# Four-layer graph neural network: attention, convolution, edge messages, gated steps

A Trainium2 kernel in Tile, and a series of changes to it. Each change is traced through the code, then its result is given.

The kernel first sorts the graph's edges into fixed-size groups through DRAM tiles such as `rec_d`, so that later layers gather and scatter with one-hot matmuls on TensorE into PSUM. Each layer normalises the residual `x` into `h` with `pre_norm`, forms its sums or messages, and later adds its result to the node state. ScalarE and VectorE move PSUM results to SBUF, often as a rounded part and a remainder made by `split2`, and DMAs carry tables such as `p2_d` and `q2_d` through DRAM. Edges that do not fit their group are handled in blocks under `tc.If(n_over > 0)`. Tile tracks every tile access, places the semaphores and gives out the slots, and the layer-two edge loop runs under `tc.manual_schedule()`.

## The inputs

The reference program's inputs, by name, type and shape:

~~~text
x: float32 [6250, 64]
src: int32 [206250]
dst: int32 [206250]
edge_attr_64: float32 [206250, 64]
edge_type_4: int32 [206250]
L0_gnn_qk_w: float32 [64, 64]
L0_gnn_qk_b: float32 [64]
L0_gnn_v_w: float32 [64, 64]
L0_gnn_v_b: float32 [64]
L0_gnn_o_w: float32 [64, 64]
L0_gnn_o_b: float32 [64]
L0_gnn_ln_g: float32 [64]
L0_gnn_ln_b: float32 [64]
L1_gnn_weight: float32 [64, 64]
L1_gnn_bias: float32 [64]
L2_gnn_W1_f: float32 [192, 128]
L2_gnn_b1_f: float32 [128]
L2_gnn_W2_f: float32 [128, 128]
L2_gnn_b2_f: float32 [128]
L2_gnn_W1_r: float32 [192, 128]
L2_gnn_b1_r: float32 [128]
L2_gnn_W2_r: float32 [128, 128]
L2_gnn_b2_r: float32 [128]
L2_gnn_Wn1: float32 [192, 128]
L2_gnn_bn1: float32 [128]
L2_gnn_Wn2: float32 [128, 64]
L2_gnn_bn2: float32 [64]
L3_gnn_W: float32 [4, 64, 64]
L3_gnn_b: float32 [4, 64]
L3_gnn_w_ih: float32 [192, 64]
L3_gnn_w_hh: float32 [192, 64]
L3_gnn_b_ih: float32 [192]
L3_gnn_b_hh: float32 [192]
~~~

## The kernel

This version passes the check below. Parts that the changes do not touch are left out, as marked.

~~~python
from contextlib import ExitStack
import concourse.bass as bass
import concourse.tile as tile
from concourse import mybir
from concourse.bass import ds
from concourse._compat import with_exitstack
F32 = mybir.dt.float32
F32R = mybir.dt.float32r
F16 = mybir.dt.float16
BF16 = mybir.dt.bfloat16
U8 = mybir.dt.uint8
U16 = mybir.dt.uint16
I32 = mybir.dt.int32
AF = mybir.ActivationFunctionType
OP = mybir.AluOpType
AX = mybir.AxisListType
P = 128
D = 64
K = 4
STEPS = 4
LN_EPS = 1e-5
class Plan:
# ... lines 23 to 39 left out
def gnn_stack(ctx: ExitStack, tc: tile.TileContext, pl: Plan, a: dict, out: bass.AP):
    nc = tc.nc
    NB, NC, NG, GB, W = pl.NB, pl.NC, pl.NG, pl.GB, pl.W
    EC, G = pl.EC, pl.G
    RF = 6
    RW = RF + D
    MSG = 2 * D
    PSUM = bass.MemoryType.PSUM
    halves = [(o, min(512, W - o)) for o in range(0, W, 512)]
    const = ctx.enter_context(tc.tile_pool(name="const", bufs=1))
    dram = ctx.enter_context(tc.tile_pool(name="dram", bufs=1, space=bass.MemoryType.DRAM))
    iota = const.tile([P, P], F32, name="iota")
    nc.gpsimd.iota(iota, pattern=[[1, P]], base=0, channel_multiplier=0,
                   allow_small_or_imprecise_dtypes=True)
    pcol = const.tile([P, 1], F32, name="pcol")
    nc.gpsimd.iota(pcol, pattern=[[0, 1]], base=0, channel_multiplier=1,
                   allow_small_or_imprecise_dtypes=True)
    ident = const.tile([P, P], F32, name="ident")
    nc.vector.tensor_scalar(ident, iota, pcol, None, op0=OP.is_equal)
    ones = const.tile([P, P], F32, name="ones")
    nc.vector.memset(ones, 1.0)
    eps = const.tile([P, 1], F32, name="eps")
    nc.vector.memset(eps, LN_EPS)
    HP = P // 2
    iota4 = const.tile([P, K * HP], F16, name="iota4")
    nc.gpsimd.iota(iota4, pattern=[[1, K * HP]], base=0, channel_multiplier=0,
                   allow_small_or_imprecise_dtypes=True)
    def load_w(name, pool=const):
        t = pool.tile(list(a[name].shape), F32, name="c_" + name)
        nc.scalar.dma_start(t, a[name])
        return t
    def load_row(name):
        t = const.tile([P, a[name].shape[1]], F32, name="c_" + name)
        nc.scalar.dma_start(t, a[name].to_broadcast([P, a[name].shape[1]]))
        return t
    x = const.tile([P, NB, D], F32, name="x")
    nc.sync.dma_start(x, a["x"].rearrange("(b p) d -> p b d", p=P))
    h = const.tile([P, NB, D], F32, name="h")
    deg2 = const.tile([P, NB, 2], F32, name="deg2")
    rec_d = dram.tile([pl.NSLOT + pl.EP, RW], F32, name="rec_d")
    rec_v = rec_d[: pl.NSLOT, :].rearrange("(t p j) r -> t p j r", p=P, j=GB)
    lid_d = dram.tile([2, NG * NC * GB, P], F16, name="lid_d")
    ak_d = [dram.tile([NB, P, K * W], U8, name=f"ak{g}_d") for g in range(NG)]
    ovl_d = dram.tile([2 * pl.EP, 8], I32, name="ovl_d")
    tab0_d = dram.tile([pl.NP, 2 * D], F32, name="tab0_d")
    tab1_d = dram.tile([pl.NP, D], F32, name="tab1_d")
    tab3_d = dram.tile([pl.NP, K * D], F32, name="tab3_d")
    p2_d = dram.tile([NB, P, 8 * D], F32R, name="p2_d")
    q_d = dram.tile([P, 2, pl.NP], F32R, name="q_d")
    v_d = dram.tile([P, NB, D], F32, name="v_d")
    e_d = dram.tile([NG * NB, P, W], F32, name="e_d")
    def normalize(dst, src_t, pool):
        s = pool.tile([P, NB], F32, name="ln_s")
        nc.vector.tensor_reduce(s, src_t, axis=AX.X, op=OP.add)
        m = pool.tile([P, NB], F32, name="ln_m")
        nc.vector.tensor_scalar(m, s, 1.0 / D, None, op0=OP.mult)
        nc.vector.tensor_tensor(dst, src_t, m[:, :, None].to_broadcast([P, NB, D]), op=OP.subtract)
        sq = pool.tile([P, NB, D], F32, name="ln_sq", bufs=1)
        nc.vector.tensor_tensor(sq, dst, dst, op=OP.mult)
        v = pool.tile([P, NB], F32, name="ln_v")
        nc.vector.tensor_reduce(v, sq, axis=AX.X, op=OP.add)
        sd = pool.tile([P, NB], F32, name="ln_sd")
        nc.scalar.activation(sd, v, AF.Sqrt, bias=eps, scale=1.0 / D)
        r = pool.tile([P, NB], F32, name="ln_r")
        nc.vector.reciprocal(r, sd)
        nc.vector.tensor_tensor(dst, dst, r[:, :, None].to_broadcast([P, NB, D]), op=OP.mult)
    def pre_norm(pool):
        normalize(h, x, pool)
        nc.vector.tensor_scalar(h, h, 0.0, None, op0=OP.max)
    def transpose_nodes(src_t, pool, psum):
        w = src_t.shape[2]
        dst = pool.tile([w + 1, pl.NP], F32, name="hT", bufs=1)
        nc.vector.memset(dst[w : w + 1, :], 1.0)
        for b0 in range(0, NB, 4):
            n = min(4, NB - b0)
            pt = psum.tile([w, 4 * P], F32, name="pt")
            for b in range(n):
                nc.tensor.transpose(pt[:, b * P : (b + 1) * P], src_t[:, b0 + b, :], ident)
            nc.scalar.copy(dst[:w, b0 * P : (b0 + n) * P], pt[:, : n * P])
        return dst
    def project(lhs, w, store, psum):
        kk, m = w.shape
        per = max(1, 512 // m)
        for b0 in range(0, NB, per):
            n = min(per, NB - b0)
            pp = psum.tile([P, per, m], F32, name="pp")
            for b in range(n):
                nc.tensor.matmul(pp[:, b, :], lhs[:kk, (b0 + b) * P : (b0 + b + 1) * P], w,
                                 start=True, stop=True)
            store(b0, n, pp)
    def table_store(tab, pool, m):
        v = tab.rearrange("(b p) m -> p b m", p=P)
        def store(b0, n, pp):
            t = pool.tile([P, pp.shape[1], m], F32, name="ts")
            nc.vector.tensor_copy(t[:, :n, :], pp[:, :n, :])
            nc.sync.dma_start(v[:, b0 : b0 + n, :], t[:, :n, :])
        return store
    def gather(g, tab, idx):
        nc.gpsimd.indirect_dma_start(out=g, out_offset=None, in_=tab,
                                     in_offset=bass.IndirectOffsetOnAxis(ap=idx, axis=0))
    def split2(hi, lo, src_t):
        nc.scalar.copy(hi, src_t)
        nc.vector.tensor_tensor(lo, src_t, hi.bitcast(F32), op=OP.subtract)
    with ExitStack() as st:
        sp = st.enter_context(tc.tile_pool(name="sort", bufs=1))
        s2 = st.enter_context(ExitStack())
        row_d = dram.tile([2, EC, P], F16, name="row_d")
        cf = sp.tile([P, EC, RF], F16, name="cf")
        nc.vector.memset(cf[:, :, 4], 1.0)
        bd = sp.tile([P, EC], F16, name="bd")
        bs = sp.tile([P, EC], F16, name="bs")
        base = sp.tile([P, EC], F32, name="base")
        key = sp.tile([P, EC], F32, name="key")
        over = sp.tile([P, EC], F16, name="over")
        iot_b = sp.tile([P, NB], F32, name="iot_b")
        nc.vector.tensor_copy(iot_b, iota[:, :NB])
        earlier = sp.tile([P, P], F32, name="earlier")
        nc.vector.tensor_scalar(earlier, iota, pcol, None, op0=OP.is_lt)
        minus = sp.tile([NB, NB], F16, name="minus")
        nc.vector.tensor_scalar(minus, ident[:NB, :NB], -1.0, None, op0=OP.mult)
        with tc.tile_pool(name="prep", bufs=1) as pp:
            keys = {}
            for n in ("dst", "src", "ety"):
                keys[n] = pp.tile([P, EC], I32, name="k_" + n)
                nc.sync.dma_start(keys[n], a[n])
            many = max(f for f in (1, 2) if NC % f == 0)
            fill = sp.tile([P, many * GB, RW], F32, name="fill")
# ... lines 167 to 174 left out
            ti = pp.tile([P, EC], I32, name="ti")
            bf = pp.tile([P, EC], F32, name="bf")
# ... lines 177 to 191 left out
            with tc.tile_pool(name="rowps", bufs=2, space=PSUM) as ps:
                for c0 in range(0, EC, P):
                    n = min(P, EC - c0)
                    pt = ps.tile([P, 2, P], F32, name="pt")
                    nc.tensor.transpose(pt[:n, 0, :], key[:, c0 : c0 + n], ident)
                    nc.tensor.transpose(pt[:n, 1, :], bf[:, c0 : c0 + n], ident)
                    rt = pp.tile([P, 2, P], F16, name="rt", bufs=3)
                    nc.vector.tensor_copy(rt[:n], pt[:n])
                    nc.sync.dma_start(row_d[:, c0 : c0 + n, :].rearrange("k t e -> t k e"), rt[:n])
            grp = pp.tile([P, EC], F32, name="grp")
# ... lines 202 to 206 left out
        kt = sp.tile([P, pl.NP], F32R, name="kt")
        w0 = load_w("w0", sp)
        w0q = sp.tile([D + 1, 2 * D], F32, name="w0q")
        nc.vector.tensor_copy(w0q[:, :D], w0[:, :D])
        nc.vector.tensor_copy(w0q[:, D:], w0[:, :D])
        hTs = [sp.tile([D + 1, 512], F32, name=f"hT{k}") for k in range(2)]
        for t in hTs:
            nc.vector.memset(t[D:, :], 1.0)
        with tc.tile_pool(name="l0i", bufs=1) as wk:
            pre_norm(wk)
        sw = s2.enter_context(tc.tile_pool(name="sortw", bufs=3))
        ps = s2.enter_context(tc.tile_pool(name="sortps", bufs=2, space=PSUM))
        def one_hot(b, w, nm, bufs):
            o = sw.tile([P, w, NB], BF16, name=nm, bufs=bufs)
            nc.vector.tensor_tensor(o, b[:, :, None].to_broadcast([P, w, NB]),
                                    iot_b[:, None, :].to_broadcast([P, w, NB]), op=OP.is_equal)
            return o
        y0 = sp.tile([NB, NB], F16, name="y0")
        nc.vector.memset(y0, float(2 * P))
        tables = {}
        def count(i):
# ... lines 228 to 230 left out
            pc = ps.tile([NB, G, NB], F32, name="pc")
# ... lines 232 to 241 left out
            y = sw.tile([NB, G, NB], F16, name="y")
# ... lines 243 to 245 left out
        aside = sp.tile([P, G], F32, name="aside")
        nc.gpsimd.iota(aside, pattern=[[1, G]], base=pl.NSLOT, channel_multiplier=EC,
                       allow_small_or_imprecise_dtypes=True)
        def load(i):
            gs = slice(i * G, (i + 1) * G)
            kr = sw.tile([P, G, P], F16, name="kr", bufs=4)
            nc.sync.dma_start(kr, row_d[0:1, gs, :].to_broadcast([P, G, P]))
            br = sw.tile([NB, G, P], F16, name="br", bufs=4)
            nc.sync.dma_start(br, row_d[1:2, gs, :].to_broadcast([NB, G, P]))
            rec = sw.tile([P, G, RW], F32, name="rec", bufs=9)
            nc.sync.dma_start(rec[:, :, RF:], a["ea"][:, gs, :])
            return kr, br, rec
        def room_of(i, br):
            y = tables[i][2]
            dt = sw.tile([NB, G, P], F16, name="dt", bufs=2)
            nc.vector.tensor_scalar(dt, br, pcol[:NB], None, op0=OP.is_equal)
            pr = ps.tile([P, G, NB], F32, name="pr")
            for t in range(G):
                nc.tensor.matmul(pr[:, t, :], dt[:, t, :], y[:, t, :], start=True, stop=True)
            return pr
        def settle(i, kr, rec, pr):
            c0 = i * G
            gs = slice(c0, c0 + G)
            at = sw.tile([P, G, NB], F32, name="at", bufs=2)
            nc.vector.tensor_tensor(at, pr, tables[i][1], op=OP.mult)
            r = sw.tile([P, G], F32, name="rank")
            nc.vector.tensor_reduce(r, at, axis=AX.X, op=OP.add)
            wi = sw.tile([P, G], F32, name="wi")
            for t in range(G):
                eq = sw.tile([P, P], F16, name="eq")
# ... lines 276 to 278 left out
            pf = sw.tile([P, G], F32, name="pf")
            nc.vector.scalar_tensor_tensor(pf, r, -float(GB), base[:, gs], op0=OP.mult, op1=OP.add)
            t1 = sw.tile([P, G], F32, name="t1")
# ... lines 282 to 284 left out
            room = sw.tile([P, G], F32, name="room")
# ... lines 286 to 291 left out
            pos = sw.tile([P, G], I32, name="pos", bufs=10)
# ... lines 293 to 300 left out
        def projected():
            for k, n0 in enumerate(range(0, pl.NP, 512)):
# ... lines 303 to 306 left out
                pt = ps.tile([P, 1024], F32, name="pst")
# ... lines 308 to 313 left out
                pv = ps.tile([P, 1024], F32, name="pst")
# ... lines 315 to 317 left out
                q2 = sw.tile([P, 2, 512], F32R, name="q2", bufs=2)
# ... lines 319 to 322 left out
                tv = sw.tile([P, 4, D], F32, name="tv", bufs=2)
# ... lines 324 to 326 left out
        def queries(g):
            qs = sw.tile([P, 2, W], F32R, name="qs", bufs=1)
            nc.sync.dma_start(qs.bitcast(F32), q_d[:, :, g * W : (g + 1) * W].bitcast(F32))
            return qs
        def scores(c, qs):
            pt = ps.tile([P, 1024], F32, name="pst")
            for k in range(2):
                for o, n in halves:
                    nc.tensor.matmul(pt[:, o : o + n], kt[:, c * P : (c + 1) * P], qs[:, k, o : o + n],
                                     start=k == 0, stop=k == 1)
            return pt
        def weights(t, pt):
            e = sw.tile([P, W], F32, name="e")
            nc.vector.tensor_scalar(e, pt[:, :W], 5.0 * D**0.5, -5.0 * D**0.5, op0=OP.min, op1=OP.max)
            nc.scalar.activation(e, e, AF.Exp, scale=1.0 / D**0.5)
            nc.scalar.dma_start(e_d[t], e)
# ... lines 343 to 381 left out
        ET = mybir.EngineType
# ... lines 383 to 385 left out
        ps = st.enter_context(tc.tile_pool(name="listps", bufs=1, space=PSUM))
        over_d = dram.tile([P, EC], F16, name="over_d")
        nc.vector.scalar_tensor_tensor(over, bd, float(NB), over, op0=OP.is_lt, op1=OP.mult)
        nc.sync.dma_start(over_d, over)
        oc = sp.tile([P, 1], F32, name="oc")
        nc.vector.tensor_reduce(oc, over, axis=AX.X, op=OP.add)
        pn = ps.tile([1, 1], F32, name="pn", bufs=1)
        nc.tensor.matmul(pn, oc, ones[:, 0:1], start=True, stop=True)
        ni = const.tile([1, 2], I32, name="ni")
        nf = sp.tile([1, 1], F32, name="nf")
# ... lines 396 to 400 left out
    def beyond(name, w, message, by=4):
        acc = dram.tile([pl.NP + P, w], F32, name="acc_" + name)
        with ExitStack() as st:
            op = st.enter_context(tc.tile_pool(name="o1" + name, bufs=1))
            wk = st.enter_context(tc.tile_pool(name="ow" + name, bufs=1))
            ps = st.enter_context(tc.tile_pool(name="op" + name, bufs=1, space=PSUM))
            z = op.tile([P, w], F32, name="z")
# ... lines 408 to 410 left out
            with tc.For_i(0, n_list, 1) as i:
                li = wk.tile([P, 8], I32, name="li")
                nc.sync.dma_start(li, ovl_d[ds(i * P, P), :])
                msg = wk.tile([P, w], F32, name="msg")
                message(wk, ps, li, msg)
                lf = wk.tile([P, 1], F32, name="lf")
                nc.vector.tensor_copy(lf, li[:, by : by + 1])
                lb = wk.tile([P, P], F32, name="lb")
                nc.vector.tensor_scalar(lb, ones, lf, None, op0=OP.mult)
                pb = ps.tile([P, 512], F32, name="pb")
                pt = pb[:, :P]
                nc.tensor.transpose(pt, lb, ident)
                same = wk.tile([P, P], F32, name="same")
# ... lines 424 to 426 left out
                old = wk.tile([P, w], F32, name="old")
# ... lines 428 to 433 left out
    def add_transposed(accT, acc, w):
        with tc.tile_pool(name="atw", bufs=2) as wk, tc.tile_pool(name="atp", bufs=2, space=PSUM) as ps:
            for b in range(NB):
                t = wk.tile([P, w], F32, name="t")
                nc.sync.dma_start(t, acc[b * P : (b + 1) * P, :w])
                pt = ps.tile([w, P], F32, name="ptt")
                nc.tensor.transpose(pt, t, ident)
                sl = accT[0:w, b * P : (b + 1) * P]
                nc.vector.tensor_tensor(sl, sl, pt, op=OP.add)
    l0 = ExitStack()
    lp = l0.enter_context(tc.tile_pool(name="l0", bufs=1))
    ve = lp.tile([P, NB, D + 1], F32, name="ve")
    nc.sync.dma_start(ve[:, :, :D], v_d)
    nc.vector.memset(ve[:, :, D:], 1.0)
    ot = lp.tile([D + 1, pl.NP], F32, name="ot")
    with ExitStack() as st:
        wk = st.enter_context(tc.tile_pool(name="bw", bufs=2))
        gp = st.enter_context(tc.tile_pool(name="bg", bufs=2))
        ps = st.enter_context(tc.tile_pool(name="bps", bufs=3, space=PSUM))
        even = gp.tile([P, 1], F32, name="even", bufs=1)
        pint = gp.tile([P, 1], I32, name="pint", bufs=1)
# ... lines 455 to 459 left out
        def load(g, c):
            r = wk.tile([P, GB, RW], F32, name="r", bufs=4)
            nc.sync.dma_start(r, rec_v[g * NC + c])
            e = None
            if c < NB:
                e = wk.tile([P, W], F32, name="e", bufs=4)
                nc.sync.dma_start(e, e_d[g * NB + c])
            return r, e
        K3 = (K - 1) * HP
        def spread(n):
            te = wk.tile([P, GB, HP], F16, name="te", bufs=4)
            nc.scalar.copy(te, ahead[n][0][:, :, 2:3].to_broadcast([P, GB, HP]))
            return te
        def hots_of(r, te, ci, fl, pool, b):
            nc.gpsimd.tensor_copy(fl[:, ci * GB : (ci + 1) * GB, :], r[:, :, 0:2])
            vv = pool.tile([P, GB, 2], F16, name="vv" + b)
            nc.gpsimd.tensor_copy(vv, r[:, :, 4:6])
            s1 = pool.tile([P, GB, P], F16, name="s1" + b)
            kd = pool.tile([P, GB, K * HP], F16, name="kd" + b)
# ... lines 479 to 488 left out
        def counts(g, c, extra, hots, pdg):
            s1, kd, vv = hots
            ak = wk.tile([P, K, W], U8, name="ak", bufs=3)
            ak2 = ak.rearrange("p k w -> p (k w)").bitcast(U16).rearrange("p (k w) -> p k w", k=K)
            for j in range(GB):
                own = g * GB + j == c
                if j % 2 == 0:
                    pa2 = ps.tile([P, 2, K, HP], F32, name="pa")
# ... lines 497 to 509 left out
        def degrees(g, pdg):
            sd = wk.tile([2, GB, HP, 2], F32, name="sd")
            nc.vector.tensor_copy(sd, pdg[:, :, :, None].to_broadcast([2, GB, HP, 2]))
            pt = ps.tile([P, GB, 2], F32, name="plt", bufs=1)
            for j in range(GB):
                nc.tensor.transpose(pt[:, j, :], sd[:, j].rearrange("k q t -> k (q t)"), ident[:2, :2])
            both = wk.tile([P, GB, 2], F32, name="both")
            nc.vector.tensor_copy(both, pt)
            odd = wk.tile([P, GB], F32, name="odd")
            nc.vector.tensor_tensor(odd, both[:, :, 1], both[:, :, 0], op=OP.subtract)
            nc.vector.tensor_scalar(odd, odd, 1.0 / 255.0, None, op0=OP.mult)
            rest = wk.tile([P, GB], F32, name="rest")
            nc.vector.scalar_tensor_tensor(rest, odd, -2.0, both[:, :, 0], op0=OP.mult, op1=OP.add)
            nc.vector.scalar_tensor_tensor(deg2[:, g * GB : (g + 1) * GB, 0], rest, even, odd, op0=OP.mult, op1=OP.add)
        def places(g, fl):
            for t0 in range(0, NC * GB, P):
                n = min(P, NC * GB - t0)
                lt = wk.tile([P, 2, P], F16, name="lt")
                for f in range(2):
                    pt = ps.tile([P, P], F32, name="plt", bufs=1)
                    nc.tensor.transpose(pt[:n], fl[:, t0 : t0 + n, f], ident)
                    nc.vector.tensor_copy(lt[:n, f, :], pt[:n])
                r0 = g * NC * GB + t0
                nc.sync.dma_start(lid_d[:, r0 : r0 + n, :].rearrange("f t e -> t f e"), lt[:n])
# ... lines 534 to 537 left out
        for n, (g, c) in enumerate(blocks):
# ... lines 539 to 542 left out
            if c == NB:
                fl = gp.tile([P, NC * GB, 2], F32, name="fl")
                extra = hots_of(r, te, NB, fl, gp, "x")
                po = ps.tile([P, 1024], F32, name="po", bufs=1)
                pdg = ps.tile([2, GB, HP], F32, name="pdg", bufs=1)
# ... lines 548 to 559 left out
            def attend(c=c, e=e, po=po):
                for o, w in halves:
                    nc.tensor.matmul(po[: D + 1, o : o + w], ve[:, c, :], e[:, o : o + w],
                                     start=(c == 0), stop=(c == NB - 1), skip_group_check=True)
# ... lines 564 to 570 left out
    with ExitStack() as st:
        ps = st.enter_context(tc.tile_pool(name="overps", bufs=1, space=PSUM))
        n_over = nc.values_load(ni[0:1, 0:1], min_val=0, max_val=pl.EP)
        n_list = nc.values_load(ni[0:1, 1:2], min_val=0, max_val=EC)
        with tc.If(n_over > 0):
            with tc.tile_pool(name="list", bufs=1) as op:
                lf = op.tile([P, 8], I32, name="lf")
# ... lines 578 to 581 left out
                over_h = op.tile([P, EC], F16, name="over_h")
                nc.sync.dma_start(over_h, over_d)
                over = op.tile([P, EC], F32, name="over")
                nc.vector.tensor_copy(over, over_h)
                pos = op.tile([P, EC], F32, name="pos")
                tot = op.tile([P, EC], F32, name="tot")
                for c0 in range(0, EC, 512):
                    n = min(512, EC - c0)
                    pq = ps.tile([P, 512], F32, name="pq", bufs=1)
# ... lines 591 to 595 left out
                later = op.tile([P, P], F32, name="later")
                nc.vector.tensor_scalar(later, iota, pcol, None, op0=OP.is_gt)
                for c0 in range(0, EC, 512):
                    n = min(512, EC - c0)
                    pq = ps.tile([P, 512], F32, name="pq", bufs=1)
                    nc.tensor.matmul(pq[:, :n], later, over[:, c0 : c0 + n], start=True, stop=True)
                    nc.vector.tensor_tensor(pos[:, c0 : c0 + n], pos[:, c0 : c0 + n], pq[:, :n], op=OP.add)
                trash = op.tile([P, EC], F32, name="trash")
# ... lines 604 to 608 left out
                lrec = op.tile([P, EC, 8], I32, name="lrec")
                nc.vector.memset(lrec, 0)
                keys = {}
                for n in ("dst", "src", "ety"):
                    keys[n] = op.tile([P, EC], I32, name="k_" + n)
# ... lines 614 to 619 left out
                with tc.For_i(0, EC, 1) as i:
                    pi = op.tile([P, 1], I32, name="pi")
                    nc.vector.tensor_copy(pi, pos[:, ds(i, 1)])
                    lr = op.tile([P, 1, 8], I32, name="lr")
# ... lines 624 to 626 left out
    with l0 as st:
        wox = lp.tile([D + 1, D + 1], F32, name="wox")
# ... lines 629 to 631 left out
        bo = lp.tile([P, D], F32, name="bo")
# ... lines 633 to 635 left out
        with tc.If(n_over > 0):
            with tc.tile_pool(name="l0o", bufs=2) as wk, tc.tile_pool(name="l0ops", bufs=2, space=PSUM) as ps:
# ... lines 638 to 640 left out
            def attend(wk, ps, li, msg):
                gs = wk.tile([P, 2 * D], F32, name="gs")
                gather(gs, tab0_d, li[:, 0:1])
                gd = wk.tile([P, 2 * D], F32, name="gd")
                gather(gd, tab0_d, li[:, 1:2])
                pr = wk.tile([P, D], F32, name="pr")
                nc.vector.tensor_tensor(pr, gs[:, :D], gd[:, :D], op=OP.mult)
                sc = wk.tile([P, 1], F32, name="sc")
# ... lines 649 to 655 left out
            with tc.tile_pool(name="l0d", bufs=1) as wk:
                da = wk.tile([P, NB, 1], F32, name="da")
                nc.sync.dma_start(da, acc.rearrange("(b p) w -> p b w", p=P)[:, :NB, D + 1 :])
                nc.vector.tensor_tensor(deg2[:, :, 0:1], deg2[:, :, 0:1], da, op=OP.add)
        wk = st.enter_context(tc.tile_pool(name="l0n", bufs=2))
        ps = st.enter_context(tc.tile_pool(name="l0nps", bufs=2, space=PSUM))
        def store_o(b0, n, pp):
            den = wk.tile([P, 7, 1], F32, name="den")
            nc.vector.tensor_scalar(den[:, :n], pp[:, :n, D:], 1e-30, None, op0=OP.max)
            nc.vector.reciprocal(den[:, :n], den[:, :n])
            y = wk.tile([P, 7, D], F32, name="yo")
            nc.vector.tensor_tensor(y[:, :n], pp[:, :n, :D], den[:, :n].to_broadcast([P, n, D]), op=OP.mult)
            nc.vector.tensor_tensor(h[:, b0 : b0 + n, :], h[:, b0 : b0 + n, :], y[:, :n], op=OP.add)
# ... lines 669 to 676 left out
    def widen(pool, src_t):
        m = pool.tile([P, W], F32R, name="mr", bufs=6)
        if turn[0] % 5 in (1, 3):
            nc.scalar.copy(m, src_t)
        else:
            nc.vector.tensor_copy(m, src_t)
        turn[0] += 1
        return m
    def sum_dense(ph, pool, load, parts, kk, between={}):
        for c in range(NB):
            m = load(c)
            for k in range(kk):
                r = widen(pool, m[:, k, :])
                for o, n in halves:
                    nc.tensor.matmul(ph[:, o : o + n], parts(c, k), r[:, o : o + n],
                                     start=(c == 0 and k == 0), stop=(c == NB - 1 and k == kk - 1))
            if c in between:
                between[c]()
    with ExitStack() as st:
        lp = st.enter_context(tc.tile_pool(name="l1", bufs=1))
        wk = st.enter_context(tc.tile_pool(name="l1w", bufs=2))
        pre_norm(wk)
        norm = lp.tile([P, NB], F32, name="norm")
# ... lines 700 to 704 left out
        h2 = lp.tile([P, NB, 2 * D], F32R, name="h2")
        for b0 in range(0, NB, GB):
            split2(h2[:, b0 : b0 + GB, :D], h2[:, b0 : b0 + GB, D:], h[:, b0 : b0 + GB, :])
        top = lp.tile([P, pl.NP], F32, name="top")
        w1 = lp.tile([P, D], F32, name="w1")
        nc.scalar.dma_start(w1[:D], a["w1"])
        nc.scalar.dma_start(w1[D:], a["w1"])
        b1 = load_row("b1")
        nc.vector.tensor_tensor(x, x, b1[:, None, :].to_broadcast([P, NB, D]), op=OP.add)
        with tc.tile_pool(name="l1ps", bufs=2, space=PSUM) as ps:
            for g in range(NG):
                held = {}
                def load_c(c):
                    if c % GB == 0:
                        held[0] = wk.tile([P, GB, W], U8, name="cc", bufs=3)
                        nc.sync.dma_start(held[0], ak_d[g][c : c + GB, :, (K - 1) * W :].rearrange("c p w -> p c w"))
                    return held[0][:, c % GB : c % GB + 1, :]
                ph = ps.tile([P, 1024], F32, name="ph")
                sum_dense(ph, wk, load_c, lambda c, k: h2[:, c, :], 1)
                nc.scalar.copy(top[:, g * W : (g + 1) * W], ph[:, :W])
        with tc.If(n_over > 0):
            nc.sync.dma_start(tab1_d.rearrange("(b p) d -> p b d", p=P), h)
            def neighbour(wk, ps, li, msg):
                gather(msg, tab1_d, li[:, 0:1])
            add_transposed(top, beyond("l1", D, neighbour), D)
        with tc.tile_pool(name="l1nps", bufs=2, space=PSUM) as ps:
            for b0 in range(0, NB, 7):
                n = min(7, NB - b0)
                pp = ps.tile([P, 7, D], F32, name="pp")
                for b in range(n):
                    bs_ = slice((b0 + b) * P, (b0 + b + 1) * P)
                    nc.tensor.matmul(pp[:, b, :], top[:, bs_], w1, start=True, stop=True)
                s = slice(b0, b0 + n)
                nc.vector.tensor_tensor(h[:, s, :], pp[:, :n, :],
                                        norm[:, s, None].to_broadcast([P, n, D]), op=OP.mult)
        nc.vector.tensor_tensor(x, x, h, op=OP.add)
    with ExitStack() as st:
        lp = st.enter_context(tc.tile_pool(name="l2", bufs=1))
        accf_d = dram.tile([P, NB, MSG], F32, name="accf_d")
        acc_r = lp.tile([P, NB, MSG], F32, name="acc_r")
        w2c = load_w("w2c", lp)
        with ExitStack() as s1:
            bp = s1.enter_context(tc.tile_pool(name="l2b", bufs=1))
            wc = bp.tile([P, 2, 2 * MSG], F32R, name="wc")
            w2d = bp.tile([P, 2 * MSG], F32, name="w2d")
            nc.scalar.dma_start(w2d[:D], a["w2c"])
            nc.scalar.dma_start(w2d[D:], a["w2c"])
            split2(wc[:, 0, :], wc[:, 1, :], w2d)
            idr = bp.tile([P, P], F32R, name="idr")
            nc.vector.tensor_copy(idr, ident)
            q2_d = dram.tile([NB, P, 4 * MSG], F32R, name="q2_d")
            w2a = load_w("w2a", lp)
            w2b = load_w("w2b", lp)
            hTs = [bp.tile([D + 1, 2 * P], F32, name=f"hT{k}") for k in range(2)]
            for t in hTs:
                nc.vector.memset(t[D:, :], 1.0)
            with tc.tile_pool(name="l2t", bufs=1) as wk:
                pre_norm(wk)
            gp = s1.enter_context(tc.tile_pool(name="l2g", bufs=2))
            wk = s1.enter_context(tc.tile_pool(name="l2w", bufs=2))
            ps = s1.enter_context(tc.tile_pool(name="l2ps", bufs=2, space=PSUM))
            ncol = bp.tile([P, 1], F32, name="ncol")
# ... lines 767 to 769 left out
            MR = 2 * MSG + 4
            msgs = [bp.tile([P, 2, 2, MR], F32R, name=f"m{k}") for k in range(4)]
            tail = bp.tile([P, 4, 4], F32, name="tail")
# ... lines 773 to 779 left out
            def run_late(n):
                while len(late) > n:
                    late.pop(0)()
            def part(tab, b):
                pc = wk.tile([P, 4 * MSG], F32R, name="pc", bufs=4)
                nc.sync.dma_start(pc.bitcast(F32), tab[b].bitcast(F32))
                return pc
            def load(g, ci):
                t = g * NC + ci
                r = wk.tile([P, GB, RW], F32, name="r", bufs=3)
                nc.sync.dma_start(r, rec_v[t])
                v = {"r": r}
                for f, nm, bufs in ((1, "st", 3), (0, "dt", 3)):
                    v["row" + nm] = row = wk.tile([P, GB, P], F16, name="row" + nm, bufs=bufs)
                    nc.scalar.dma_start(row, lid_d[f : f + 1, t * GB : (t + 1) * GB, :].to_broadcast([P, GB, P]))
                if ci < NB:
                    v["pc"] = part(p2_d, ci)
                return v
            def hot(v, nm, f):
                v[nm] = o = wk.tile([P, GB, P], F32R, name=nm)
                nc.vector.tensor_tensor(o, v["r"][:, :, f : f + 1].to_broadcast([P, GB, P]),
                                        iota[:, None, :].to_broadcast([P, GB, P]), op=OP.is_equal)
            def turned(v, j0):
                n = min(4, GB - j0)
                pe = ps.tile([P, 4, P], F32, name="pe", bufs=1)
                for j in range(n):
                    nc.tensor.matmul(pe[:, j, :], v["ea2"][:, j0 + j, :], idr, start=True, stop=True)
                nc.scalar.copy(v["eat"][:, j0 : j0 + n, :], pe[:, :n, :])
            def away(v):
                v["aw"] = aw = wk.tile([P, GB, P], F16, name="away", bufs=1)
                nc.scalar.activation(aw, v["rowst"], AF.Abs, bias=ncol)
            def near(v):
                v["st"] = st_ = wk.tile([P, GB, P], F32R, name="st", bufs=3)
                nc.scalar.activation(st_, v.pop("aw"), AF.Relu, bias=ones[:, 0:1], scale=-1.0)
            def parted(v):
                v["ea2"] = ea2 = wk.tile([P, GB, 2 * D], F32R, name="ea2", bufs=3)
                ea = v["r"][:, :, RF:]
                nc.scalar.copy(ea2[:, :, :D], ea)
                nc.vector.tensor_tensor(ea2[:, :, D:], ea, ea2[:, :, :D].bitcast(F32), op=OP.subtract)
            def ready(v, w):
                if v:
                    v["eat"] = wk.tile([P, GB, P], F32R, name="eat")
                    v["dt"] = dt = wk.tile([P, GB, P], F32R, name="dt")
                    nc.vector.tensor_scalar(dt, v["rowdt"], pcol, None, op0=OP.is_equal)
                if w:
                    away(w)
                yield
                if v:
                    turned(v, 0)
                    hot(v, "so", 1)
                yield
                if v:
                    for j0 in range(4, GB, 4):
                        turned(v, j0)
                    hot(v, "do", 0)
                yield
                if w:
                    near(w)
                    parted(w)
            def tables(bank):
                for k, b0 in enumerate(range(0, NB, 2)):
                    n = min(2, NB - b0)
                    hT = hTs[k % 2]
                    pt = bank()
                    for b in range(n):
                        nc.tensor.transpose(pt[:D, b * P : (b + 1) * P], h[:, b0 + b, :], ident)
                    nc.scalar.copy(hT[:D, : n * P], pt[:D, : n * P])
                    yield
                    for w, tab in ((w2a, p2_d), (w2b, q2_d)):
                        kk = w.shape[0]
                        pp = bank().rearrange("p (n m) -> p n m", n=2)
                        for b in range(n):
                            nc.tensor.matmul(pp[:, b, :], hT[:kk, b * P : (b + 1) * P], w, start=True, stop=True)
                        t = wk.tile([P, 2, 2, 2 * MSG], F32R, name="tk", bufs=1)
                        split2(t[:, 0, :n, :], t[:, 1, :n, :], pp[:, :n, :])
                        for b in range(n):
                            nc.gpsimd.dma_start(tab[b0 + b].rearrange("p (k m) -> p k m", k=2).bitcast(F32), t[:, :, b, :].bitcast(F32))
                        yield
            banks = [lambda: ps.tile([P, 2, 2 * MSG], F32, name="ph").rearrange("p n m -> p (n m)")]
            made = tables(lambda: banks[0]())
            def queries(g):
                qb = gp.tile([P, GB, 4 * MSG], F32R, name="qb")
                nc.sync.dma_start(qb.bitcast(F32), q2_d[g * GB : (g + 1) * GB].rearrange("b p m -> p b m").bitcast(F32))
                return qb
            s1.enter_context(tc.manual_schedule())
            for _ in range(3 * -(-GB // 2)):
                next(made, None)
            banks[0] = lambda: ps.tile([P, 4, P], F32, name="pe", bufs=1).rearrange("p n m -> p (n m)")
# ... lines 868 to 874 left out
            for bi, (g, ci) in enumerate(blocks):
                v = loaded.pop(0)
                c = ci if ci < NB else None
                if ci == 0:
                    qb = qbs.pop(0)
                    pf = ps.tile([P, 8, 2, MSG], F32, name="pf", bufs=1)
# ... lines 881 to 884 left out
                if ci == max(NB - 4, 1):
                    own = gp.tile([P, GB, 4 * MSG], F32R, name="own", bufs=1)
                    nc.sync.dma_start(own.bitcast(F32), p2_d[g * GB : (g + 1) * GB].rearrange("b p m -> p b m").bitcast(F32))
                steps = ready(*(loaded + [None, None])[:2])
                pr = ps.tile([P, 2 * MSG + 4], F32, name="pr", bufs=1) if c is not None else None
                for j0 in range(0, GB, 2):
                    n = min(2, GB - j0)
                    ph = ps.tile([P, 2, 2 * MSG], F32, name="ph")
# ... lines 893 to 908 left out
                    def scatter(j0=j0, n=n, m=m, v=v, pf=pf, pr=pr, ci=ci, c=c, g=g):
                        for j in range(j0, j0 + n):
# ... lines 911 to 913 left out
                            if c is None:
                                pr = ps.tile([P, 2 * MSG + 4], F32, name="pr", bufs=1)
                            nc.tensor.matmul(pr, v["so"][:, j, :], m[:, j - j0, 1, :], start=(c is None or j == 0),
                                             stop=(c is None or j == GB - 1))
                            if c is None or j == GB - 1:
                                cb = g * GB + j if c is None else c
                                prc = wk.tile([P, 2 * MSG + 4], F32, name="prc")
                                nc.scalar.copy(prc, pr)
                                for k in range(2):
                                    nc.gpsimd.tensor_tensor(acc_r[:, cb, :], acc_r[:, cb, :],
                                                            prc[:, k * MSG : (k + 1) * MSG], op=OP.add)
                                nc.gpsimd.tensor_tensor(deg2[:, cb, 1:2], deg2[:, cb, 1:2],
                                                        prc[:, 2 * MSG : 2 * MSG + 1], op=OP.add)
                        if ci == NB and j0 + n == GB:
                            sl = wk.tile([P, GB, MSG], F32, name="sl", bufs=1)
                            nc.scalar.copy(sl, pf[:, :GB, 0, :])
                            nc.vector.tensor_tensor(sl, sl, pf[:, :GB, 1, :], op=OP.add)
                            nc.sync.dma_start(accf_d[:, g * GB : (g + 1) * GB, :], sl)
                    late.append(scatter)
                    run_late(2)
                    next(steps, None)
                    if j0 == 0:
                        next(made, None)
                for _ in steps:
                    pass
                next(made, None)
# ... lines 940 to 942 left out
        acc_f = st.enter_context(tc.tile_pool(name="l2a", bufs=1)).tile([P, NB, MSG], F32, name="acc_f")
        nc.sync.dma_start(acc_f, accf_d)
        with tc.If(n_over > 0):
            with tc.tile_pool(name="l2o", bufs=1) as op:
                w2x = op.tile([D, 2 * MSG], F32, name="w2x")
                nc.sync.dma_start(w2x, a["w2c"])
                pq_d = dram.tile([2, pl.NP, 2 * MSG], F32, name="pq_d")
                ea_r = a["ea"].rearrange("p t d -> (p t) d")
                with tc.tile_pool(name="l2u", bufs=2) as wk:
                    for k, tab in ((0, p2_d), (1, q2_d)):
                        for b in range(NB):
                            t = wk.tile([P, 4 * MSG], F32R, name="t")
                            nc.sync.dma_start(t.bitcast(F32), tab[b].bitcast(F32))
                            u = wk.tile([P, 2 * MSG], F32, name="u")
                            nc.vector.tensor_tensor(u, t[:, : 2 * MSG].bitcast(F32),
                                                    t[:, 2 * MSG :].bitcast(F32), op=OP.add)
                            nc.sync.dma_start(pq_d[k, b * P : (b + 1) * P, :], u)
                def edge(way):
                    def message(wk, ps, li, msg):
                        gs = wk.tile([P, 2 * MSG], F32, name="gs")
                        gather(gs, pq_d[0], li[:, 0:1])
                        gd = wk.tile([P, 2 * MSG], F32, name="gd")
                        gather(gd, pq_d.rearrange("k n m -> (k n) m"), lq(wk, li))
                        ge = wk.tile([P, D], F32, name="ge")
                        gather(ge, ea_r, li[:, 3:4])
                        pt = ps.tile([D, P], F32, name="pte")
                        nc.tensor.transpose(pt, ge, ident)
                        gt = wk.tile([D, P], F32, name="gt")
                        nc.vector.tensor_copy(gt, pt)
                        pm = ps.tile([P, 2 * MSG], F32, name="pme")
# ... lines 973 to 979 left out
                    def lq(wk, li):
                        i2 = wk.tile([P, 1], I32, name="i2")
                        nc.vector.tensor_scalar(i2, li[:, 1:2], pl.NP, None, op0=OP.add)
                        return i2
                    return message
                for way, acc, by in ((0, acc_f, 4), (1, acc_r, 5)):
                    o = beyond("l2" + "fr"[way], MSG + way, edge(way), by)
                    with tc.tile_pool(name="l2v", bufs=1) as wk:
                        t = wk.tile([P, NB, MSG + way], F32, name="t")
# ... lines 989 to 992 left out
        wk = st.enter_context(tc.tile_pool(name="l2n", bufs=2))
        ps = st.enter_context(tc.tile_pool(name="l2nps", bufs=1, space=PSUM))
# ... lines 995 to 1004 left out
        for b0 in range(0, NB, 4):
# ... lines 1006 to 1008 left out
            for name, t, m in (("f", acc_f, MSG), ("r", acc_r, MSG), ("d", deg2, 2), ("h", h, D)):
                pt = ps.tile([m, 4 * P], F32, name="pt" + name)
                for b in range(n):
                    nc.tensor.transpose(pt[:, b * P : (b + 1) * P], t[:, b0 + b, :m], ident)
                ts[name] = wk.tile([m, 4 * P], F32, name="t" + name)
                nc.scalar.copy(ts[name][:, :w], pt[:, :w])
            pg = ps.tile([MSG, 4 * P], F32, name="pg")
# ... lines 1016 to 1018 left out
            ag = wk.tile([MSG, 4 * P], F32, name="ag")
            nc.vector.tensor_copy(ag[:, :w], pg[:, :w])
            pz = ps.tile([MSG, 4 * P], F32, name="pz")
            nc.tensor.matmul(pz[:, :w], wn1a, ag[:, :w], start=True, stop=False)
            nc.tensor.matmul(pz[:, :w], wn1b, ts["h"][:, :w], start=False, stop=True)
            z = wk.tile([MSG, 4 * P], F32, name="z")
            nc.scalar.activation(z[:, :w], pz[:, :w], AF.Relu, bias=bn1)
            po = ps.tile([P, 4, D], F32, name="po")
# ... lines 1027 to 1029 left out
    with ExitStack() as st:
        lp = st.enter_context(tc.tile_pool(name="l3", bufs=1))
        with tc.tile_pool(name="l3i", bufs=1) as wk:
            pre_norm(wk)
        fT = lp.tile([D + 1, pl.NP], F32, name="fT")
        nc.vector.memset(fT[D:, :], 1.0)
        t2 = lp.tile([P, NB, K, 2 * D], F32R, name="t2")
# ... lines 1037 to 1040 left out
        wi = lp.tile([P, 4 * D], F32, name="wi")
        nc.scalar.dma_start(wi[:D], a["wg"][:D, :])
        nc.scalar.dma_start(wi[D:], a["wg"][:D, :])
        wh = lp.tile([D + 1, 4 * D], F32, name="wh")
        nc.scalar.dma_start(wh[:D], a["wg"][D:, :])
        nc.scalar.dma_start(wh[D:], a["bg"][0:1, :])
        bh = lp.tile([D + 1, 4 * D], F32, name="bh")
        nc.scalar.dma_start(bh[D:], a["bg"][1:2, :])
        nc.vector.tensor_tensor(wh[D:], wh[D:], bh[D:], op=OP.add)
        idr = lp.tile([P, P], F32R, name="idr")
        nc.vector.tensor_copy(idr, ident)
        far_d = dram.tile([NB, P, 2 * D], F32R, name="far_d")
        z = lp.tile([P, 2 * D], F32, name="z")
# ... lines 1054 to 1056 left out
        wk = st.enter_context(tc.tile_pool(name="l3w", bufs=2))
        sps = st.enter_context(tc.tile_pool(name="l3sps", bufs=2, space=PSUM))
        ps = st.enter_context(tc.tile_pool(name="l3gps", bufs=2, space=PSUM))
        def turned(b0, n):
            pt = ps.tile([D, 4, P], F32, name="pt", bufs=1)
            for b in range(n):
                nc.tensor.transpose(pt[:, b, :], h[:, b0 + b, :], ident)
            nc.scalar.copy(fT[:D, b0 * P : (b0 + n) * P], pt[:, :n].rearrange("p b q -> p (b q)"))
        def values(b0, n):
            pp = ps.tile([P, 2, 4 * D], F32, name="pg")
            for b in range(n):
                nc.tensor.matmul(pp[:, b], fT[:, (b0 + b) * P : (b0 + b + 1) * P], w3, start=True, stop=True)
            p4 = pp[:, :n].rearrange("p b (k d) -> p b k d", k=K)
            split2(t2[:, b0 : b0 + n, :, :D], t2[:, b0 : b0 + n, :, D:], p4)
        def cut_up(b0, b1, most):
            return [(b, min(most, b1 - b)) for b in range(b0, b1, most)]
        def beyond_tiles(step):
            with tc.If(n_over > 0):
                with tc.tile_pool(name="l3o", bufs=1) as w2:
                    for b in range(NB):
                        u = w2.tile([P, K, D], F32, name="u")
# ... lines 1078 to 1082 left out
                def typed(wk, ps, li, msg):
                    gather(msg, tab3_d.rearrange("n (k d) -> (n k) d", k=K), li[:, 2:3])
                acc = beyond(f"l3{step}", D, typed)
                with tc.tile_pool(name="l3q", bufs=1) as w2:
                    for b in range(NB):
                        u = w2.tile([P, D], F32, name="u")
                        nc.sync.dma_start(u, acc[b * P : (b + 1) * P, :])
                        v = w2.tile([P, 2 * D], F32R, name="v")
                        split2(v[:, :D], v[:, D:], u)
                        nc.sync.dma_start(far_d[b].bitcast(F32), v.bitcast(F32))
        def gates(g, top):
            for j in range(0, GB, 2):
# ... lines 1095 to 1097 left out
                pg = ps.tile([P, 2, 4 * D], F32, name="pg")
# ... lines 1099 to 1103 left out
                rz = wk.tile([P, 2, 2 * D], F32, name="rz")
                nc.scalar.activation(rz[:, :n], pg[:, :n, : 2 * D], AF.Sigmoid)
                q = wk.tile([P, 2, D], F32, name="q")
                nc.vector.tensor_tensor(q[:, :n], rz[:, :n, :D], pg[:, :n, 3 * D :], op=OP.mult)
                nc.vector.tensor_tensor(q[:, :n], q[:, :n], pg[:, :n, 2 * D : 3 * D], op=OP.add)
                nn = wk.tile([P, 2, D], F32, name="nn")
# ... lines 1110 to 1119 left out
        NL = NB - GB
        for step in range(STEPS):
            for g in range(NG):
                def load_a(c):
                    m = wk.tile([P, K, W], U8, name="m", bufs=4)
                    nc.sync.dma_start(m.rearrange("p k w -> p (k w)"), ak_d[g][c])
                    return m
                ph = sps.tile([P, 1024], F32, name="ph")
                def add_far(g=g, ph=ph):
                    fo = wk.tile([P, GB, 2 * D], F32R, name="fo", bufs=1)
                    nc.sync.dma_start(fo.bitcast(F32), far_d[g * GB : (g + 1) * GB].rearrange("b p d -> p b d").bitcast(F32))
                    for j in range(GB):
                        nc.tensor.matmul(ph[:, j * P : (j + 1) * P], fo[:, j, :], idr, start=False, stop=False,
                                         skip_group_check=True)
# ... lines 1134 to 1154 left out
                top = wk.tile([P, W], F32, name="top")
# ... lines 1156 to 1166 left out
    def edges(t, pad):
        rest = np.full((pl.EP - pl.E, *t.shape[1:]), pad, t.dtype)
        return np.concatenate([t, rest]).reshape(P, pl.EC, *t.shape[1:])
    def cat(rows):
        return np.concatenate([np.concatenate(r, axis=1) for r in rows], axis=0)
    def row(t):
        return t.reshape(1, -1)
# ... lines 1174 to 1207 left out
def kernel(**inputs):
# ... lines 1209 to 1214 left out
    for name, t in _lay_out(pl, inputs).items():
        t = np.ascontiguousarray(t)
        arrays[f"in_{name}_dram"] = t
        args[name] = nc.dram_tensor(f"in_{name}_dram", t.shape, mybir.dt.from_np(t.dtype),
                                    kind="ExternalInput").ap()
    out = nc.dram_tensor("out_0_dram", (pl.N, D), F32, kind="ExternalOutput").ap()
# ... lines 1221 to 1225 left out
~~~

## The check

Each version is built for the chip and then run in the instruction-level simulator with its race detector on. The run must end, and the outputs must be finite and agree with the reference within bounds. A version can fail by a data race (a PSUM bank conflict among them), a semaphore race, a deadlock, NaN or inf, wrong values, a read of memory that it has not written, or a refusal by the build. The simulator fills memory that was never written with NaN and refuses most reads of bytes that still belong to an earlier tile. Tile gives a tile its slot at its first write; tiles of one tag take their slots in the order in which the code first writes them, while other ready work may be reordered; a deadlock over slots is found when the kernel is built.

## Change 1, to the kernel above

~~~diff
--- before.py
+++ after.py
@@ -753,13 +753,20 @@
             idr = bp.tile([P, P], F32R, name="idr")
             nc.vector.tensor_copy(idr, ident)
             q2_d = dram.tile([NB, P, 4 * MSG], F32R, name="q2_d")
-            w2a = load_w("w2a", lp)
-            w2b = load_w("w2b", lp)
-            hTs = [bp.tile([D + 1, 2 * P], F32, name=f"hT{k}") for k in range(2)]
-            for t in hTs:
-                nc.vector.memset(t[D:, :], 1.0)
-            with tc.tile_pool(name="l2t", bufs=1) as wk:
+            with tc.tile_pool(name="l2t", bufs=2) as wk, tc.tile_pool(name="l2tps", bufs=2, space=PSUM) as ps:
                 pre_norm(wk)
+                hT = transpose_nodes(h, wk, ps)
+                def keep(tab):
+                    def store(b0, n, pp):
+                        t = wk.tile([P, 2, 2, 2 * MSG], F32R, name="tk")
+                        split2(t[:, 0, :n, :], t[:, 1, :n, :], pp[:, :n, :])
+                        for b in range(n):
+                            nc.sync.dma_start(tab[b0 + b].rearrange("p (k m) -> p k m", k=2).bitcast(F32), t[:, :, b, :].bitcast(F32))
+                    return store
+                w2a = load_w("w2a", lp)
+                w2b = load_w("w2b", lp)
+                project(hT, w2a, keep(p2_d), ps)
+                project(hT, w2b, keep(q2_d), ps)
             gp = s1.enter_context(tc.tile_pool(name="l2g", bufs=2))
             wk = s1.enter_context(tc.tile_pool(name="l2w", bufs=2))
             ps = s1.enter_context(tc.tile_pool(name="l2ps", bufs=2, space=PSUM))
~~~

The change computes the layer-two tables up front with `transpose_nodes`, `project` and a `keep` store, dropping the local `hTs` tiles, while the generator `tables` and its `next(made, None)` calls stay. Two things are to be checked: whether the eager stores fill all of `p2_d` and `q2_d` in the layout their readers expect, and whether the `hTs` that `tables` still uses names tiles whose pool is open.

With `m` = 256, `project` takes `per` = 512 // 256 = 2 blocks a step, and `range(0, NB, per)` reaches all `NB` blocks. `keep` puts the rounded half in `t[:, 0]` and the remainder in `t[:, 1]`, and each store views a 512-element row as `k=2` by 256, which is the layout `part` and `queries` load. The tables are filled.

`tables` still executes `hT = hTs[k % 2]`. That name now reaches `hTs = [sp.tile([D + 1, 512], F32, name=f"hT{k}") for k in range(2)]`, tiles of pool `sort`, one slot each. The `ExitStack` of `sort` ends ahead of `l0 = ExitStack()`. The first `next(made, None)` writes `nc.scalar.copy(hT[:D, : n * P], pt[:D, : n * P])`.

A tile is released only after all its accessors, so `hT0` waits for this copy. The copy needs `h` from layer two's `pre_norm`, hence `x` from layer one, hence `top` and other tiles of pools opened after `sort` closed. Those pools take over the space of `sort`, which waits for `hT0`. The circle is closed.

Verdict: it deadlocks.

Result: the version deadlocked.

~~~text
DeadlockException: Deadlock detected!
  line 1228, in kernel: with tile.TileContext(nc) as tc:
~~~

## Change 2, to the kernel above

~~~diff
--- before.py
+++ after.py
@@ -753,13 +753,20 @@
             idr = bp.tile([P, P], F32R, name="idr")
             nc.vector.tensor_copy(idr, ident)
             q2_d = dram.tile([NB, P, 4 * MSG], F32R, name="q2_d")
-            w2a = load_w("w2a", lp)
-            w2b = load_w("w2b", lp)
-            hTs = [bp.tile([D + 1, 2 * P], F32, name=f"hT{k}") for k in range(2)]
-            for t in hTs:
-                nc.vector.memset(t[D:, :], 1.0)
-            with tc.tile_pool(name="l2t", bufs=1) as wk:
+            with tc.tile_pool(name="l2t", bufs=2) as wk, tc.tile_pool(name="l2tps", bufs=2, space=PSUM) as ps:
                 pre_norm(wk)
+                hT = transpose_nodes(h, wk, ps)
+                def keep(tab):
+                    def store(b0, n, pp):
+                        t = wk.tile([P, 2, 2, 2 * MSG], F32R, name="tk")
+                        split2(t[:, 0, :n, :], t[:, 1, :n, :], pp[:, :n, :])
+                        for b in range(n):
+                            nc.sync.dma_start(tab[b0 + b].rearrange("p (k m) -> p k m", k=2).bitcast(F32), t[:, :, b, :].bitcast(F32))
+                    return store
+                w2a = load_w("w2a", lp)
+                w2b = load_w("w2b", lp)
+                project(hT, w2a, keep(p2_d), ps)
+                project(hT, w2b, keep(q2_d), ps)
             gp = s1.enter_context(tc.tile_pool(name="l2g", bufs=2))
             wk = s1.enter_context(tc.tile_pool(name="l2w", bufs=2))
             ps = s1.enter_context(tc.tile_pool(name="l2ps", bufs=2, space=PSUM))
@@ -862,9 +869,6 @@
                 nc.sync.dma_start(qb.bitcast(F32), q2_d[g * GB : (g + 1) * GB].rearrange("b p m -> p b m").bitcast(F32))
                 return qb
             s1.enter_context(tc.manual_schedule())
-            for _ in range(3 * -(-GB // 2)):
-                next(made, None)
-            banks[0] = lambda: ps.tile([P, 4, P], F32, name="pe", bufs=1).rearrange("p n m -> p (n m)")
             qbs = [queries(0)]
             loaded = [load(*b) for b in blocks[:3]]
             away(loaded[0])
@@ -932,11 +936,8 @@
                     late.append(scatter)
                     run_late(2)
                     next(steps, None)
-                    if j0 == 0:
-                        next(made, None)
                 for _ in steps:
                     pass
-                next(made, None)
                 if ci == NB:
                     run_late(0)
             run_late(0)
~~~

The change computes the layer-two tables up front with `transpose_nodes`, `project` and a `keep` store, and removes every call that advanced the generator `made`. Two things are to be checked: whether the two `project` calls write every block of `p2_d` and `q2_d`, both halves, before `queries` and `part` read them, and whether nothing that still executes depends on the removed `hTs` or the unadvanced generator.

`project` walks `range(0, NB, per)` with `per` = 512 // 256 = 2 and `n = min(per, NB - b0)`, so its `store` sees every block once per table. `split2` fills `t[:, 0, :n, :]` and `t[:, 1, :n, :]`, and the DMA of `t[:, :, b, :]` covers 2 × 256 = 512 elements, a whole row of `p2_d` or `q2_d`. Both are DRAM tiles whose accesses Tile tracks, so the loads in `queries` and `part`, coming later in the code, wait on the stores' completion semaphores. In PSUM, `pt` and `pp` take one bank each in two slots: four of eight.

With the local `hTs` gone, the name points at tiles of the closed pool `sort`, and in layer two only the body of `tables` reads it. `made = tables(lambda: banks[0]())` creates a generator, and Python runs none of its body until it is advanced. All three `next(made, None)` calls are removed, so layer two issues no instruction on those tiles. The `pe` tag is still used by `turned`, which allocates its own tile.

Verdict: it passes the check.

Result: the version passed the check.

## Change 3, on top of change 2

~~~diff
--- before.py
+++ after.py
@@ -710,15 +710,12 @@
         nc.scalar.dma_start(w1[:D], a["w1"])
         nc.scalar.dma_start(w1[D:], a["w1"])
         b1 = load_row("b1")
-        nc.vector.tensor_tensor(x, x, b1[:, None, :].to_broadcast([P, NB, D]), op=OP.add)
         with tc.tile_pool(name="l1ps", bufs=2, space=PSUM) as ps:
             for g in range(NG):
-                held = {}
                 def load_c(c):
-                    if c % GB == 0:
-                        held[0] = wk.tile([P, GB, W], U8, name="cc", bufs=3)
-                        nc.sync.dma_start(held[0], ak_d[g][c : c + GB, :, (K - 1) * W :].rearrange("c p w -> p c w"))
-                    return held[0][:, c % GB : c % GB + 1, :]
+                    cc = wk.tile([P, 1, W], U8, name="cc", bufs=6)
+                    nc.sync.dma_start(cc[:, 0, :], ak_d[g][c][:, (K - 1) * W :])
+                    return cc
                 ph = ps.tile([P, 1024], F32, name="ph")
                 sum_dense(ph, wk, load_c, lambda c, k: h2[:, c, :], 1)
                 nc.scalar.copy(top[:, g * W : (g + 1) * W], ph[:, :W])
@@ -738,6 +735,7 @@
                 nc.vector.tensor_tensor(h[:, s, :], pp[:, :n, :],
                                         norm[:, s, None].to_broadcast([P, n, D]), op=OP.mult)
         nc.vector.tensor_tensor(x, x, h, op=OP.add)
+        nc.vector.tensor_tensor(x, x, b1[:, None, :].to_broadcast([P, NB, D]), op=OP.add)
     with ExitStack() as st:
         lp = st.enter_context(tc.tile_pool(name="l2", bufs=1))
         accf_d = dram.tile([P, NB, MSG], F32, name="accf_d")
@@ -843,27 +841,6 @@
                 if w:
                     near(w)
                     parted(w)
-            def tables(bank):
-                for k, b0 in enumerate(range(0, NB, 2)):
-                    n = min(2, NB - b0)
-                    hT = hTs[k % 2]
-                    pt = bank()
-                    for b in range(n):
-                        nc.tensor.transpose(pt[:D, b * P : (b + 1) * P], h[:, b0 + b, :], ident)
-                    nc.scalar.copy(hT[:D, : n * P], pt[:D, : n * P])
-                    yield
-                    for w, tab in ((w2a, p2_d), (w2b, q2_d)):
-                        kk = w.shape[0]
-                        pp = bank().rearrange("p (n m) -> p n m", n=2)
-                        for b in range(n):
-                            nc.tensor.matmul(pp[:, b, :], hT[:kk, b * P : (b + 1) * P], w, start=True, stop=True)
-                        t = wk.tile([P, 2, 2, 2 * MSG], F32R, name="tk", bufs=1)
-                        split2(t[:, 0, :n, :], t[:, 1, :n, :], pp[:, :n, :])
-                        for b in range(n):
-                            nc.gpsimd.dma_start(tab[b0 + b].rearrange("p (k m) -> p k m", k=2).bitcast(F32), t[:, :, b, :].bitcast(F32))
-                        yield
-            banks = [lambda: ps.tile([P, 2, 2 * MSG], F32, name="ph").rearrange("p n m -> p (n m)")]
-            made = tables(lambda: banks[0]())
             def queries(g):
                 qb = gp.tile([P, GB, 4 * MSG], F32R, name="qb")
                 nc.sync.dma_start(qb.bitcast(F32), q2_d[g * GB : (g + 1) * GB].rearrange("b p m -> p b m").bitcast(F32))
~~~

The change loads the layer-one counts one block at a time into `cc`, moves the addition of `b1` to `x` after that of `h`, and deletes `tables`, `banks` and `made`. Two things are to be checked: whether each `cc` tile holds the block and shape that `sum_dense` slices while its slot is held, and whether no remaining code uses the deleted names.

`ak_d[g][c]` is a `[P, K * W]` block, and `[:, (K - 1) * W :]` takes its last `W` columns, exactly the shape of `cc[:, 0, :]`. `sum_dense` is called with `kk` = 1, so it slices only `m[:, 0, :]`, which `widen` copies into an `mr` tile. Each `cc` has one writer and one reader. With six slots, the seventh load waits until the first tile's `widen` has read it, and that read waits for nothing later.

`tables` was a generator function and `made` its generator, which the version it starts from never advances, so their removal takes no instruction away. `room_of` and `settle` index a `tables` too, but that is the dictionary from `tables = {}` in the sort section. `held` is used only in the replaced `load_c`.

The moved addition reads `b1`, a `const` tile that stays allocated. Between the old position and the new one, only `nc.vector.tensor_tensor(x, x, h, op=OP.add)` touches `x`. Layer two's `pre_norm` comes after both sums, so it sees `x` + `h` + `b1`.

Verdict: it passes the check.

Result: the version passed the check.

## Change 4, to the kernel above

~~~diff
--- before.py
+++ after.py
@@ -710,15 +710,12 @@
         nc.scalar.dma_start(w1[:D], a["w1"])
         nc.scalar.dma_start(w1[D:], a["w1"])
         b1 = load_row("b1")
-        nc.vector.tensor_tensor(x, x, b1[:, None, :].to_broadcast([P, NB, D]), op=OP.add)
         with tc.tile_pool(name="l1ps", bufs=2, space=PSUM) as ps:
             for g in range(NG):
-                held = {}
                 def load_c(c):
-                    if c % GB == 0:
-                        held[0] = wk.tile([P, GB, W], U8, name="cc", bufs=3)
-                        nc.sync.dma_start(held[0], ak_d[g][c : c + GB, :, (K - 1) * W :].rearrange("c p w -> p c w"))
-                    return held[0][:, c % GB : c % GB + 1, :]
+                    cc = wk.tile([P, 1, W], U8, name="cc", bufs=6)
+                    nc.sync.dma_start(cc[:, 0, :], ak_d[g][c][:, (K - 1) * W :])
+                    return cc
                 ph = ps.tile([P, 1024], F32, name="ph")
                 sum_dense(ph, wk, load_c, lambda c, k: h2[:, c, :], 1)
                 nc.scalar.copy(top[:, g * W : (g + 1) * W], ph[:, :W])
~~~

The change removes the addition of `b1` to `x` ahead of the layer-one sums and makes `load_c` fetch one block per call into a six-slot `cc` tile. Two things are to be checked: whether `x` still receives `b1` once before layer two reads it, and whether each `cc` tile carries the slice of `ak_d` that `sum_dense` expects for block `c`.

`b1 = load_row("b1")` still brings the bias row into a `const` tile. From that line to the end of layer one, the updates are the copies in `widen`, the matmuls into `ph`, the copy into `top`, the `n_over` block that adds to `top`, the matmuls into `pp`, the product of `pp` and `norm` into `h`, and `nc.vector.tensor_tensor(x, x, h, op=OP.add)`. None of these lines takes `b1` as an operand.

The bias does not enter through the weights either. `w1` has `P` = 128 rows, filled by `a["w1"]` twice over 64 rows each, and `top` carries the sums of the two halves of `h2`; no row of ones is present. Layer one therefore leaves `x` + `h`, and layer two's `pre_norm` normalises a residual that lacks one bias row for every node.

The other place holds. `ak_d[g][c][:, (K - 1) * W :]` is `[P, W]`, `cc[:, 0, :]` has that shape, and `sum_dense` with `kk` = 1 slices index 0 only. A `cc` slot is reused only after `widen` has read it. The missing addition alone makes the values wrong.

Verdict: it gives wrong values.

Result: the version gave wrong values.

~~~text
output 0 (6250, 64): relative error 4.021e-02 (under 2e-2 is asked for); farthest at (2417, 33): 0.9415349960327148 for 1.622238278388977
~~~

## Change 5, on top of change 2

~~~diff
--- before.py
+++ after.py
@@ -710,15 +710,12 @@
         nc.scalar.dma_start(w1[:D], a["w1"])
         nc.scalar.dma_start(w1[D:], a["w1"])
         b1 = load_row("b1")
-        nc.vector.tensor_tensor(x, x, b1[:, None, :].to_broadcast([P, NB, D]), op=OP.add)
         with tc.tile_pool(name="l1ps", bufs=2, space=PSUM) as ps:
             for g in range(NG):
-                held = {}
                 def load_c(c):
-                    if c % GB == 0:
-                        held[0] = wk.tile([P, GB, W], U8, name="cc", bufs=3)
-                        nc.sync.dma_start(held[0], ak_d[g][c : c + GB, :, (K - 1) * W :].rearrange("c p w -> p c w"))
-                    return held[0][:, c % GB : c % GB + 1, :]
+                    cc = wk.tile([P, 1, W], U8, name="cc", bufs=6)
+                    nc.sync.dma_start(cc[:, 0, :], ak_d[g][c][:, (K - 1) * W :])
+                    return cc
                 ph = ps.tile([P, 1024], F32, name="ph")
                 sum_dense(ph, wk, load_c, lambda c, k: h2[:, c, :], 1)
                 nc.scalar.copy(top[:, g * W : (g + 1) * W], ph[:, :W])
@@ -738,6 +735,7 @@
                 nc.vector.tensor_tensor(h[:, s, :], pp[:, :n, :],
                                         norm[:, s, None].to_broadcast([P, n, D]), op=OP.mult)
         nc.vector.tensor_tensor(x, x, h, op=OP.add)
+        nc.vector.tensor_tensor(x, x, b1[:, None, :].to_broadcast([P, NB, D]), op=OP.add)
     with ExitStack() as st:
         lp = st.enter_context(tc.tile_pool(name="l2", bufs=1))
         accf_d = dram.tile([P, NB, MSG], F32, name="accf_d")
~~~

The change moves the addition of `b1` to `x` from before the layer-one sums to after `h` is added, and makes `load_c` fetch one block per call. Two things are to be checked: whether `x` receives `b1` exactly once before the next `pre_norm` reads it, and whether each `cc` tile gives `sum_dense` the block's last `W` columns, intact until `widen` has read them.

In the version it starts from, `b1` is added to `x` right after `load_row`. That line goes, and the same line appears after `nc.vector.tensor_tensor(x, x, h, op=OP.add)`. Between the two positions the code works on `h2`, `ph`, `top`, `pp` and `h`, and `x` is touched only by the addition of `h`. Layer one's own `pre_norm` lies ahead of both positions and layer two's lies after both. `b1` is a `const` tile, still allocated, so `x` gets one bias and one `h`, with only the order of two sums exchanged.

`ak_d[g][c]` is `[P, K * W]`, and columns from `(K - 1) * W` on are `W` wide, matching `cc[:, 0, :]`. `sum_dense` passes `kk` = 1 and reads `m[:, 0, :]`. The tag `cc` has six slots of one block each. Every tile is written by one DMA and read by one `widen`; Tile makes `widen` wait for the DMA's completion and makes the seventh load wait for the first tile's release. `widen` copies into `mr`, so the matmuls never need `cc`.

Verdict: it passes the check.

Result: the version passed the check.
